# A change to a kernel

A Trainium2 kernel in raw Bass. Each change is traced through the code before it is run; then its result is given, and at the end why.

## The inputs

The reference program's inputs, by name, type and shape:

~~~text
L0_attn_x: float32 [8, 512, 128]
L0_attn_proj_mat: float32 [8, 128]
L0_attn_Wq: float32 [128, 128]
L0_attn_bq: float32 [128]
L0_attn_Wk: float32 [128, 128]
L0_attn_bk: float32 [128]
L0_attn_Wv: float32 [128, 128]
L0_attn_bv: float32 [128]
L0_attn_Wo: float32 [128, 128]
L0_attn_bo: float32 [128]
L0_ffn_W1: float32 [8, 128, 512]
L0_ffn_b1: float32 [8, 512]
L0_ffn_W2: float32 [8, 512, 128]
L0_ffn_b2: float32 [8, 128]
L0_ffn_Wr: float32 [128, 8]
L0_ffn_br: float32 [8]
~~~

## The kernel

This version passes the check below. Parts that the changes do not touch are left out, as marked.

~~~python
import math
from contextlib import ExitStack
import concourse.bass as bass
from concourse import mybir
F32 = mybir.dt.float32
U32 = mybir.dt.uint32
BF16 = mybir.dt.bfloat16
F16 = mybir.dt.float16
ALU = mybir.AluOpType
ACT = mybir.ActivationFunctionType
AX = mybir.AxisListType
P = 128
BATCH, LEN = 8, 512
LT = LEN // P
TILES = BATCH * LT
HEADS, DH = 16, 8
HG = 4
G = HEADS // HG
PADH = P // G
FEAT = 128
SPL = 3
PADW = PADH + DH
STK = SPL * SPL * DH
EXP, HID, HT = 8, 512, 4
UC = 1024
UNITS = 2 * HG * G * LEN // UC
# ... lines 27 to 33 stand in the diff
MAGIC = 12582912.0
# ... lines 35 to 37 left out
MAGIC_LAST = 0.5 - 1.0 / 256
TOPK = 2
ROWS = BATCH * LEN
REGION = ROWS + P
XW = P + 3
N_TILES = 72
UNROLL = 8
RING_X = UNROLL
QUAD = UNROLL // 2
AHEAD = 2
# ... lines 48 to 55 stand in the diff
    return sum((x in POOL_SQ) == pool for x in range(u))
def build(nc, x, proj, Wq, bq, Wk, bk, Wv, bv, Wo, bo, W1, b1, W2, b2, Wr, br,
          c_ident, c_negi, c_mask, c_iota, c_base, c_tile, c_tri, c_tok, c_pad, out):
    parts_dram = nc.dram_tensor("parts_dram", [BATCH, 2, SPL, P, LEN], BF16).ap()
    routed_dram = nc.dram_tensor("routed_dram", [(EXP + 1) * REGION, XW], F32).ap()
# ... lines 61 to 64 left out
    with ctx:
        def sb(name, shape, dt=F32):
            return ctx.enter_context(nc.sbuf_tensor(name, shape, dt))
        def sem(name):
            return ctx.enter_context(nc.semaphore(name))
        ident = sb("ident", [P, P])
# ... lines 71 to 76 left out
        wo_perm = sb("wo_perm", [P, P])
# ... lines 78 to 84 left out
        bo_bc = sb("bo_bc", [P, P])
# ... lines 86 to 92 stand in the diff
        base = sb("base", [P, EXP])
        base_0 = sb("base_0", [P, EXP])
# ... lines 95 to 100 stand in the diff
        xr_T = sb("xr_T", [P, LEN])
# ... lines 102 to 108 left out
        slot_k = sb("slot_k", [P, TOPK, LT, EXP])
# ... lines 110 to 116 stand in the diff
        warm = sb("warm", [P, LT])
        x_all = sb("x_all", [P, TILES, P])
        x_in = sb("x_in", [P, LT, P])
# ... lines 120 to 127 stand in the diff
        kvT = sb("kvT", [P, 2, FEAT])
# ... lines 129 to 134 left out
        mv = sb("mv", [P, LT, 2])
# ... lines 136 to 163 stand in the diff
        rstd_f = take(BATCH * LT).rearrange("p (r t) -> p r t", r=BATCH)
        shift_f = take(BATCH * LT).rearrange("p (r t) -> p r t", r=BATCH)
        ang = ctx.enter_context(nc.psum_tensor("ang", [P, 3, UC], F32))
        misc = ctx.enter_context(nc.psum_tensor("misc", [P, 2, 512], F32))
        banks = [ang[:, i // 2, (i % 2) * 512:(i % 2) * 512 + 512] for i in range(6)] + \
# ... lines 169 to 175 stand in the diff
            "angles", "rounded", "reduced", "sines", "sq_v", "sq_p",
            "xT_mm", "xT_ev", "q_mm", "q_ev", "k_mm", "k_ev", "v_mm", "v_ev", "split", "parts_out",
            "kvT_mm", "kvT_ev", "kv_mm", "kv_ev", "c_mm", "c_ev", "out_mm", "out_ev", "wo_mm",
# ... lines 179 to 192 stand in the diff
        block = ctx.enter_context(nc.Block())
        def wait(eng, name, per, b, off):
            sm = s[name] if isinstance(name, str) else name
            if isinstance(b, int):
                if per * b + off > 0:
                    eng.wait_ge(sm, per * b + off)
            else:
                eng.wait_ge(sm, b * per + off)
        def hold(eng, name, per, b, off):
            wait(eng, name, per, b, off)
            if not isinstance(b, int):
                eng.sem_inc(s["held"], 1)
        def back(i, r, n):
            return (i, r - n) if r >= n else (i - 1, r - n + UNROLL)
        def dense(pads):
            return pads.rearrange("p n (a w) -> p n a w", a=HG)[:, :, :, 0:DH]
        tile8 = [P, LT, EXP]
        def over(v, shape):
            return v.broadcast_to(shape)
# ... lines 212 to 227 left out
            eng.tensor_tensor(f, f, p[:, 0, :], ALU.subtract).then_inc(s["split"], 1)
            hold(eng, "split", 6, b, n + 1)
            eng.tensor_copy(p[:, 1, :], f).then_inc(s["split"], 1)
            wait(eng, "split", 6, b, n + 2)
            eng.tensor_tensor(p[:, 2, :], f, p[:, 1, :], ALU.subtract).then_inc(s["split"], 1)
# ... lines 233 to 238 left out
        def _(sp):
# ... lines 240 to 275 left out
            for dst, src in ((iota[:, :], c_iota.partition_broadcast(P)), (base[:, :], c_base.partition_broadcast(P)),
                             (base_0[:, :], c_base.partition_broadcast(P)), (tile_no[:, :], c_tile.partition_broadcast(P)),
                             (tri[:, :], c_tri), (pad_rows[:, :], c_pad)):
                sp.dma_start(dst, src).then_inc(s["wload"], 16)
# ... lines 280 to 307 stand in the diff
                    hold(sp, "y_at_ok", TOPK, i, r // QUAD + 1 - TOPK)
                    hold(sp, "xb_ok", UNROLL, i, r + 1 - RING_X)
                sp.dma_start(xg[:, r, :], routed_dram[bass.ds(row, P), :]).then_inc(x_in_sem[r], 16)
# ... lines 311 to 316 stand in the diff
            for r in range(UNROLL):
                sp.wait_ge(y_sem[r], 16 * N_TILES // UNROLL)
# ... lines 319 to 327 left out
        def _(pe):
# ... lines 329 to 352 left out
            for i in (1, 2):
                mm = pe.transpose(raw_bank[1][:, (i - 1) * P:i * P], w_raw[:, i, :], ident[:, :])
# ... lines 355 to 357 left out
            pe.wait_ge(s["negi_in"], 16)
# ... lines 359 to 365 stand in the diff
                    pe.wait_ge(s["raw_ev"], 2)
# ... lines 367 to 397 left out
            def reduce_turns(b, ph, u):
                wait(pe, "rounded", UNITS, b, u + 1)
                for t in range(2):
                    mm = pe.matmul(ang[:, slot(ph, u), t * 512:(t + 1) * 512], negi[:, :],
                                   turns[:, u % 2, t * 512:(t + 1) * 512], start=False, stop=True,
                                   skip_group_check=True)
                mm.then_inc(s["reduced"], 1)
# ... lines 405 to 451 left out
            def wo_product(b):
                wait(pe, "out_ev", 1, b, 1)
                for t in range(LT):
                    mm = pe.matmul(misc[:, 1, t * P:(t + 1) * P], outT[:, t * P:(t + 1) * P], woT[:, :],
                                   start=True, stop=True)
                mm.then_inc(s["wo_mm"], 1)
            def rows_T(b, *free):
                wait(pe, "xn_ok", 1, b, 1)
                wait(pe, *free)
                for t in range(LT):
                    mm = pe.transpose(misc[:, 1, t * P:(t + 1) * P], rows_s[:, t, 0:P], ident[:, :])
                mm.then_inc(s["xr_mm"], 1)
            def logits(b, *free):
                wait(pe, "xr_ev", 1, b, 1)
                wait(pe, *free)
                for t in range(LT):
                    mm = pe.matmul(misc[:, 1, t * EXP:(t + 1) * EXP], xr_T[:, t * P:(t + 1) * P], wr_s[:, :],
                                   start=True, stop=True)
                mm.then_inc(s["lg_mm"], 1)
            def ranks(b, *free):
                wait(pe, "picked", 1, b, 1)
                wait(pe, *free)
                o = misc[:, 1, :]
                n = LT * EXP
                pe.matmul(o[:, 0:n], tri[:, :], picks[:, :], start=True, stop=False, skip_group_check=True)
                for t in range(1, LT):
                    pe.matmul(o[:, t * EXP:n], ones_b[:, :], picks[:, 0:n - t * EXP],
                              start=False, stop=False, skip_group_check=True)
                for t in range(LT):
# ... lines 481 to 486 stand in the diff
                for u in range(UNITS):
# ... lines 488 to 493 stand in the diff
                        x_T(b + 1, *(("q_ev", 1, b, 1) if first else ("v_ev", 1, b, 1)))
# ... lines 495 to 498 left out
                    if u == 2 and not first:
                        out_product(b - 1, 3, 0)
# ... lines 501 to 516 stand in the diff
                        kv_turn(b)
# ... lines 518 to 532 left out
            first_heads(2)
# ... lines 534 to 576 stand in the diff
                mm.then_inc(s["h_t"], 1)
            def second_layer(i, r):
                wait(pe, "h_e", UNROLL, i, r + 1)
                wait(pe, "y_e", UNROLL, i, r - 1)
                for j in range(HT):
                    mm = pe.matmul(y_bank[r % 2][:, 0:P], hidT[:, r % 2, j * P:(j + 1) * P],
                                   w_now[:, r % W_RING, AT_W2 + j * P:AT_W2 + (j + 1) * P],
                                   start=(j == 0), stop=(j == HT - 1))
# ... lines 585 to 599 stand in the diff
            def out_evac(b):
                wait(act, "out_mm", HG, b, HG)
                wait(act, "c_ev", 1, b, 1)
                wait(act, "wo_mm", 1, b, 0)
                act.activation(outT[:, :], misc[:, 1, :], ACT.Identity, bias=c_sum[:, :]).then_inc(s["out_ev"], 1)
# ... lines 605 to 612 left out
            def sines(b, ph, u):
# ... lines 614 to 621 left out
                act.activation(f[:, 1, :], a, ACT.Sin, scale=TWO_PI / 2).then_inc(s["sines"], 1)
# ... lines 623 to 628 stand in the diff
                for t in range(LT):
                    ins = act.activation(rows_s[:, t, 0:P], y[:, t, :], ACT.Identity,
                                         bias=shift[:, t:t + 1], scale=rstd[:, t:t + 1])
                ins.then_inc(s["xn_ok"], 1)
            act.dma_start(ident[:, :], c_ident).then_inc(s["k_in"], 16)
            act.dma_start(x_in[:, :, :], x_rows[0]).then_inc(s["xin_in"], 16)
            for dst, src in ((bqk[0:1, :], bk.unsqueeze(0)), (bqk[1:2, :], bq.unsqueeze(0))):
# ... lines 636 to 641 stand in the diff
            proj_evac(0, 0, 1)
            proj_evac(0, 1, 0)
            act.wait_ge(s["sel_mm"], 1)
            for half in range(2):
                at = slice(half * LEN // 2, (half + 1) * LEN // 2)
                act.activation(stk[:, 0, 0, :, at], sel_out[0:STK, :, at], ACT.Copy).then_inc(s["sel_ev"], 1)
            def body(b, ph):
# ... lines 649 to 654 stand in the diff
                        normalize(b - 1)
                    if u in (6, 7) and not last:
                        proj_evac(b + 1, u - 6, 1)
                    if u == 8 and not first:
# ... lines 659 to 681 stand in the diff
                               experts[:, bass.ds(x_e, 1), :].rearrange("p a n -> p (a n)"), ACT.Copy)\
                    .then_inc(s["w_ok"], 1)
            def gates(i, q):
                at = slice(q * QUAD, (q + 1) * QUAD)
                wait(act, "gap_ok", TOPK, i, q + 1)
                wait(act, "y_e", UNROLL, i, (q - 1) * QUAD)
                act.activation(gate[:, at, :], gap[:, at, :], ACT.Sigmoid, scale=2.0).then_inc(s["gate_ok"], 1)
                wait(act, "gate_ok", TOPK, i, q + 1)
            def scale_input(i, r):
                if r % QUAD == 0:
                    gates(i, r // QUAD)
                wait(act, "xb_ok", UNROLL, i, r + 1)
                x_b = xb[:, r % W_RING, :]
# ... lines 695 to 702 stand in the diff
                        scale_input(*back(i, r, 1))
# ... lines 704 to 713 left out
        def _(dve):
            dve.memset(zero_t[:, :], 0.0).then_inc(s["consts"], 1)
            dve.memset(minus_2[:, :], -2.0)
            dve.memset(minus_half[:, :], -0.5)
# ... lines 718 to 723 stand in the diff
            def permuted(w, bank, col):
# ... lines 725 to 739 left out
            dve.tensor_scalar(bqk_t[:, :], raw_bank[0][:, P:P + 2], TURN, None, ALU.mult).then_inc(s["raw_ev"], 1)
# ... lines 741 to 819 left out
                                  over(br_bc[:, :].unsqueeze(1), tile8), ALU.add).then_inc(s["lg_ok"], 1)
# ... lines 821 to 844 left out
            def residual(b):
                wait(dve, "wo_mm", 1, b, 1)
                dve.wait_ge(s["bo_ok"], BATCH)
                dve.wait_ge(s["wload"], 16 * N_WLOADS)
                xb = x_all[:, b * LT:(b + 1) * LT, :] if isinstance(b, int) else x_all[:, bass.ds(b * LT, LT), :]
                dve.tensor_tensor(y[:, :, :], misc[:, 1, :].rearrange("p (t d) -> p t d", t=LT), xb, ALU.add)\
# ... lines 851 to 857 stand in the diff
            def body(b, ph):
                first = isinstance(b, int) and b == 0
                last = isinstance(b, int) and b == BATCH - 1
                for u in range(UNITS):
# ... lines 862 to 867 stand in the diff
                    for step, piece in (() if first else AFTER_ROUND):
# ... lines 869 to 873 left out
                        square(b, u - 2)
# ... lines 875 to 880 stand in the diff
                        late_setup()
# ... lines 882 to 892 left out
            sequences(body)
# ... lines 894 to 936 stand in the diff
                dve.tensor_copy(xgT[:, r % 2, :], xT_bank[r % 2][:, 0:P]).then_inc(s["xT_e"], 1)
            def relu(i, r):
                wait(dve, "h_t", UNROLL, i, r + 1)
# ... lines 940 to 966 left out
            def output(i, r):
                wait(dve, "y_t", UNROLL, i, r + 1)
                wait(dve, "xbg_ok", UNROLL, i, r + 1)
                wait(dve, y_sem[r], 16, i, 0)
# ... lines 971 to 982 stand in the diff
                        if r == AHEAD:
# ... lines 984 to 1003 left out
        def _(pool):
# ... lines 1005 to 1012 left out
            def rsqrt(per, n, base):
                wait(pool, "ln_aggr", per, n, base + 1)
                pool.tensor_tensor(rstd[:, :], mv[:, :, 1], eps_t[:, :], ALU.add).then_inc(s["ln_eps"], 1)
                wait(pool, "ln_eps", per, n, base + 1)
                pool.tensor_tensor(shift[:, :], zero_t[:, :], mv[:, :, 0], ALU.subtract)
                pool.tensor_tensor(rstd[:, :], rstd[:, :], half_t[:, :], ALU.pow).then_inc(s["ln_pow"], 1)
                wait(pool, "ln_pow", per, n, base + 1)
                pool.tensor_tensor(shift[:, :], shift[:, :], rstd[:, :], ALU.mult).then_inc(s["ln_shift"], 1)
# ... lines 1021 to 1055 left out
            def slots_of_picks(b):
                wait(pool, "slot_ok", 1, b, 1)
# ... lines 1058 to 1077 stand in the diff
                wait(pool, "y_e", UNROLL, i, r + 1 - W_RING)
                pool.tensor_tensor(xb[:, r % W_RING, :], xg[:, r % RING_X, 0:P], w_now[:, r % W_RING, AT_B2:AT_B1],
# ... lines 1080 to 1086 stand in the diff
                        hold(pool, "y_e", UNROLL, j, q + 1)
# ... lines 1088 to 1134 left out
~~~

## The check

Each version is built for the chip and then run in the instruction-level simulator with its race detector on. The run must end, and the outputs must be finite and agree with the reference within bounds. A version can fail by a data race, a semaphore race, a deadlock, NaN or inf, wrong values, a read of memory that it has not written, or a refusal by the build. The simulator fills memory that was never written with NaN and refuses most reads of bytes that still belong to an earlier tile.

## Change 1, to the kernel above

~~~diff
--- before.py
+++ after.py
@@ -27,7 +27,7 @@
 HALF = UNITS // 2
 RING = 3
 KV_STEP = [4, 5, 6, 7, 8, 9, 10, 11]
-N_WLOADS = 14
+N_WLOADS = 12
 N_SETUP = 8
 POOL_SQ = (1, 3, 4, 6, 8, 10, 12)
 TURN = 1.0 / (2.0 * math.pi * math.sqrt(DH))
@@ -48,8 +48,11 @@
 SEND_LAG = 3
 AT_W2, AT_B2, AT_B1 = HID, 2 * HID, 2 * HID + P
 WROW = AT_B1 + HT
-EARLY = HG * G * LEN // 2 // WROW
 W_RING = 4
+EARLY_TILES = 40
+EARLY_BATCHES = 6
+BIAS_E = EXP // 2
+ADDS_ON_DVE = 24
 def slot(phase, u):
     return (UNITS * phase + u) % RING
 def before(u, pool):
@@ -86,7 +89,6 @@
         pr = sb("pr", [STK, 3, FEAT])
         prb = sb("prb", [STK, 3, FEAT], BF16)
         proj_stk = sb("proj_stk", [STK, FEAT], BF16)
-        sel = sb("sel", [P, SPL, G, STK], BF16)
         wr_s = sb("wr_s", [P, EXP])
         br_bc = sb("br_bc", [P, EXP])
         iota = sb("iota", [P, EXP])
@@ -95,6 +97,7 @@
         tile_no = sb("tile_no", [P, N_TILES])
         tri = sb("tri", [P, P], F16)
         ones_b = sb("ones_b", [P, P], F16)
+        part_32 = sb("part_32", [P, 1])
         pad_rows = sb("pad_rows", [P, XW])
         rows_s = sb("rows_s", [P, LT, XW])
         ends_u = sb("ends_u", [P, EXP], U32)
@@ -110,7 +113,6 @@
         slots = sb("slots", [P, TOPK, LT], U32)
         b1_raw = sb("b1_raw", [EXP * HT, P])
         b1_s = sb("b1_s", [P, EXP * HT])
-        b2_s = sb("b2_s", [EXP, P])
         eps_t = sb("eps_t", [P, LT])
         half_t = sb("half_t", [P, LT])
         zero_t = sb("zero_t", [P, LT])
@@ -120,8 +122,10 @@
         xT = sb("xT", [P, LEN])
         qk_f = sb("qk_f", [P, 2, LEN])
         parts = sb("parts", [P, 2, SPL, LEN], BF16)
-        weights_mem = sb("weights_mem", [P, EXP * WROW])
-        stk = weights_mem[0:STK, 0:HG * G * LEN].bitcast(BF16).rearrange("p (s a g n) -> p s a g n", s=2, a=HG, g=G)
+        stk = sb("stk", [STK, 2, HG, G, LEN], BF16)
+        experts = sb("experts", [P, EXP, WROW])
+        n_sel = SPL * G * STK
+        sel = experts[:, 0, 0:n_sel // 2].bitcast(BF16).rearrange("p (i g r) -> p i g r", i=SPL, g=G)
         v_pad = sb("v_pad", [P, LT, G, HG * PADW])
         turns = sb("turns", [P, 2, UC], F16)
         feats = sb("feats", [P, HALF, 2, UC])
@@ -136,28 +140,35 @@
         rstd = sb("rstd", [P, LT])
         shift = sb("shift", [P, LT])
         fflat = feats[:, :, :, :].rearrange("p a b c -> p (a b c)")
-        experts = weights_mem[:, :].rearrange("p (e n) -> p e n", e=EXP)
         free_at = [0]
         def take(n):
             free_at[0] += n
             return fflat[:, free_at[0] - n:free_at[0]]
+        fflat_early = HALF // 2 * 2 * UC
         w_now = take(W_RING * WROW).rearrange("p (r n) -> p r n", r=W_RING)
         xg = take(RING_X * XW).rearrange("p (r n) -> p r n", r=RING_X)
         xb = take(W_RING * P).rearrange("p (r n) -> p r n", r=W_RING)
         xgT = take(2 * P).rearrange("p (r n) -> p r n", r=2)
         hidT = take(2 * HID).rearrange("p (r n) -> p r n", r=2)
-        y_row = take(UNROLL * P).rearrange("p (r n) -> p r n", r=UNROLL)
         first_pick = take(UNROLL).rearrange("p (r n) -> p r n", r=UNROLL)
         spare = take(UNROLL).rearrange("p (r n) -> p r n", r=UNROLL)
         gap = take(UNROLL).rearrange("p (r n) -> p r n", r=UNROLL)
         gate = take(UNROLL).rearrange("p (r n) -> p r n", r=UNROLL)
         y_at = take(UNROLL).rearrange("p (r n) -> p r n", r=UNROLL).bitcast(U32)
-        ended = take(N_TILES * EXP).rearrange("p (i e) -> p i e", i=N_TILES)
+        assert free_at[0] <= fflat_early
+        y_row = take(UNROLL * P).rearrange("p (r n) -> p r n", r=UNROLL)
         assert free_at[0] >= BATCH * TOPK * LEN
-        tiles_f = take(4 * EXP).rearrange("p (k e) -> p k e", k=4)
-        tab_f = take(6 * N_TILES).rearrange("p (k i) -> p k i", k=6)
-        tab_row = take(N_TILES).bitcast(U32)
-        tab_e = take(N_TILES).bitcast(U32)
+        tflat = qk_f[:, :, :].rearrange("p s n -> p (s n)")
+        table_at = [0]
+        def cut(n):
+            table_at[0] += n
+            return tflat[:, table_at[0] - n:table_at[0]]
+        ended = cut(EARLY_TILES * EXP).rearrange("p (i e) -> p i e", i=EARLY_TILES)
+        tiles_f = cut(8 * EXP).rearrange("p (k e) -> p k e", k=8)
+        e_f, start_f, row_f = (cut(EARLY_TILES) for _ in range(3))
+        e_w, spare_f = (cut(N_TILES) for _ in range(2))
+        tab_row, tab_e = (cut(N_TILES).bitcast(U32) for _ in range(2))
+        bias_part = (xT[:, :], x_in[:, :, :].rearrange("p t d -> p (t d)"))
         y_back = fflat[:, 0:BATCH * TOPK * LEN].rearrange("p (r k t d) -> p r k t d", r=BATCH, k=TOPK, t=LT)
         stats_f = take(BATCH * LT * 6).rearrange("p (r t n) -> p r t n", r=BATCH, t=LT)
         mv_f = take(BATCH * LT * 2).rearrange("p (r t n) -> p r t n", r=BATCH, t=LT)
@@ -169,7 +180,7 @@
                 [misc[:, i, :] for i in range(2)]
         raw_bank = banks[4:6]
         sel_out = ang[:, 1:3, :].rearrange("p s (g n) -> p (s g) n", n=LEN)
-        xT_bank, h_bank, y_bank = banks[0:2], banks[2:4], banks[6:8]
+        xT_bank, h_bank, y_bank = banks[0:2], banks[2:4], banks[4:6]
         s = {n: sem(n) for n in (
             "k_in", "qv_in", "bias_in", "proj_in", "negi_in", "late_in", "wload", "xload", "xin_in", "v_zero", "consts",
             "raw_T", "raw_ev", "pad_ok", "setup", "sel_0", "sel_ok", "sel_mm", "sel_ev",
@@ -179,14 +190,13 @@
             "y_ok", "bo_ok", "ln_stat", "ln_aggr", "ln_eps", "ln_pow", "ln_shift", "xn_ok", "xr_mm", "xr_ev",
             "lg_mm", "lg_ok", "top_ok", "idx_ok", "no_ok", "off_ok", "hot_ok", "picked", "meta", "rk_mm", "slot_ok", "based",
             "slotk_ok", "slots_ok", "scattered", "pads_at", "pads_in", "rt", "tab_ok",
-            "w1_in", "b1_mm", "b1_ok", "b2_mm", "b2_ok", "gap_ok", "gate_ok", "xbg_ok",
+            "w1_in", "w2_in", "b1_in", "b2_in", "b1_mm", "b1_ok", "bp_mm", "bp_ev", "b2_mm", "b2_ok", "gap_ok", "gate_ok", "xbg_ok",
             "xT_t", "xT_e", "h_t", "h_e", "y_t", "y_e", "w_ok", "xb_ok", "pick1", "pick2", "y_at_ok",
             "sum2", "fin_stat", "fin_aggr", "fin_eps", "fin_rstd", "fin_shift", "stored",
             "fin_ok",
             "held",
         )}
         stk_in = [[sem(f"stk_in{side}{g}") for g in range(HG)] for side in range(2)]
-        w2_in = [sem(f"w2_in{part}") for part in range(2)]
         x_in_sem = [sem(f"x_tile_in{r}") for r in range(RING_X)]
         y_sem = [sem(f"y_sent{r}") for r in range(UNROLL)]
         y_in_sem = [sem(f"y_in{r}") for r in range(BATCH)]
@@ -280,28 +290,29 @@
             own = c_tok.rearrange("(q t) s c -> s q t c", t=LT)
             for q in range(LT):
                 sp.dma_start(rows_s[q * P // LT:(q + 1) * P // LT, :, P:P + 2], own[q]).then_inc(s["wload"], 16)
-            sp.dma_start(b1_raw[:, :], b1.rearrange("e (j p) -> (e j) p", p=P)).then_inc(s["wload"], 16)
-            sp.dma_start(b2_s[:, :], b2).then_inc(s["wload"], 16)
+            def load_second(lo, hi):
+                for x_e in range(lo, hi):
+                    sp.dma_start(experts[:, x_e, AT_W2:AT_B2].rearrange("p (j d) -> p j d", j=HT),
+                                 W2[x_e].rearrange("(j p) d -> p j d", p=P)).then_inc(s["w2_in"], 16)
+            def load_first(lo, hi):
+                sp.dma_start(experts[:, lo:hi, 0:HID], W1[lo:hi].rearrange("e d h -> d e h")).then_inc(s["w1_in"], 16)
             for b in range(1, BATCH - 1):
                 load_x(b + 1)
                 stack(b)
+                if b == 1:
+                    load_second(0, BIAS_E)
+                    sp.dma_start(experts[:, :, AT_B2:AT_B1], b2.unsqueeze(0).broadcast_to([P, EXP, P]))\
+                        .then_inc(s["b2_in"], 16)
+                if b == 2:
+                    load_second(BIAS_E, EXP)
+                if b in (3, 4):
+                    load_first((b - 3) * BIAS_E, (b - 2) * BIAS_E)
             stack(BATCH - 1)
             sp.dma_start(routed_dram[EXP * REGION:EXP * REGION + P, :], pad_rows[:, :]).then_inc(s["pads_in"], 16)
-            for part, (lo, hi) in enumerate(((0, EARLY), (EARLY, EXP))):
-                sp.wait_ge(s["angles"], UNITS * (BATCH - 1) + HALF * (part + 1))
-                for x_e in range(lo, hi):
-                    sp.dma_start(experts[:, x_e, AT_W2:AT_B2].rearrange("p (j d) -> p j d", j=HT),
-                                 W2[x_e].rearrange("(j p) d -> p j d", p=P)).then_inc(w2_in[part], 16)
-                sp.dma_start(experts[:, lo:hi, 0:HID], W1[lo:hi].rearrange("e d h -> d e h")).then_inc(s["w1_in"], 16)
-            sp.wait_ge(s["pads_at"], 1)
-            ends = nc.values_load_multi_w_load_instructions(
-                ends_u[0:1, :], engines=[mybir.EngineType.SP], min_val=0, max_val=EXP * REGION - P)[1]
-            for end in ends:
-                sp.dma_start(routed_dram[bass.ds(end, P), :], pad_rows[:, :]).then_inc(s["pads_in"], 16)
             sp.wait_ge(s["tab_ok"], 2)
             rows = entries(mybir.EngineType.SP, tab_row, 0, (EXP + 1) * REGION - P)
-            sp.wait_ge(s["scattered"], 16 * TOPK * TILES)
-            sp.wait_ge(s["pads_in"], 16 * (EXP + 1))
+            sp.wait_ge(s["scattered"], 16 * TOPK * LT * EARLY_BATCHES)
+            sp.wait_ge(s["out_mm"], HG * (BATCH - 1) + HG // 2)
             def load_tile(i, r, row):
                 if i:
                     hold(sp, "xT_t", UNROLL, i, r + 1 - RING_X)
@@ -311,6 +322,15 @@
             for r in range(UNROLL):
                 load_tile(0, r, rows[r])
             for i in range(1, N_TILES // UNROLL):
+                if i == EARLY_TILES // UNROLL:
+                    sp.wait_ge(s["pads_at"], 1)
+                    ends = nc.values_load_multi_w_load_instructions(
+                        ends_u[0:1, :], engines=[mybir.EngineType.SP], min_val=0, max_val=EXP * REGION - P)[1]
+                    for end in ends:
+                        sp.dma_start(routed_dram[bass.ds(end, P), :], pad_rows[:, :]).then_inc(s["pads_in"], 16)
+                    sp.wait_ge(s["tab_ok"], 4)
+                    sp.wait_ge(s["scattered"], 16 * TOPK * TILES)
+                    sp.wait_ge(s["pads_in"], 16 * (EXP + 1))
                 rows = entries(mybir.EngineType.SP, tab_row, i, (EXP + 1) * REGION - P)
                 for r in range(UNROLL):
                     load_tile(i, r, rows[r])
@@ -359,7 +379,10 @@
             def wo_turn():
                 pe.wait_ge(s["pad_ok"], 2)
                 pe.wait_ge(s["xT_ev"], 2)
-                pe.transpose(misc[:, 0, 0:P], wo_perm[:, :], ident[:, :]).then_inc(s["raw_T"], 1)
+                pe.transpose(misc[:, 0, 0:P], wo_perm[:, :], ident[:, :])
+                pe.wait_ge(s["b1_in"], 16)
+                pe.transpose(misc[:, 0, P:P + EXP * HT], b1_raw[:, :], ident[0:EXP * HT, 0:EXP * HT])\
+                    .then_inc(s["raw_T"], 1)
             def first_heads(i):
                 if i == 0:
                     pe.wait_ge(s["sel_ok"], 1)
@@ -481,6 +504,23 @@
                     mm = pe.matmul(o[:, n:n + EXP], ones_b[:, :], picks[:, t * EXP:(t + 1) * EXP],
                                    start=False, stop=(t == LT - 1), skip_group_check=True)
                 mm.then_inc(s["rk_mm"], 1)
+            def bias_partial(h, *free):
+                pe.wait_ge(s["w2_in"], 16 * EXP)
+                pe.wait_ge(s["b1_ok"], 1)
+                wait(pe, *free)
+                for x_e in range(h * BIAS_E, (h + 1) * BIAS_E):
+                    at = (x_e % BIAS_E) * P
+                    for j in range(HT):
+                        b1_col = b1_s[:, x_e * HT + j:x_e * HT + j + 1]
+                        mm = pe.matmul(misc[32 * j:32 * j + 32, 0, at:at + P], b1_col.broadcast_to([P, 32]),
+                                       experts[:, x_e, AT_W2 + j * P:AT_W2 + (j + 1) * P],
+                                       start=True, stop=True, skip_group_check=True)
+                mm.then_inc(s["bp_mm"], 1)
+            def bias_final(h, *free):
+                pe.wait_ge(s["bp_ev"], h + 1)
+                wait(pe, *free)
+                pe.matmul(misc[:, 1, :], part_32[:, :].broadcast_to([P, P]), bias_part[h], start=True, stop=True)\
+                    .then_inc(s["b2_mm"], 1)
             def body(b, ph):
                 first = isinstance(b, int) and b == 0
                 last = isinstance(b, int) and b == BATCH - 1
@@ -488,6 +528,8 @@
                     angles(b, ph, u)
                     if not (first and u == 0):
                         reduce_turns(b, ph, u - 1)
+                    if last and u in (0, 2):
+                        bias_partial(u // 2, *(("v_ev", 1, b, 1) if u == 0 else ("bp_ev", 1, 0, 1)))
                     if u == 0 and not first:
                         out_product(b - 1, 2, 0)
                     if u == 1 and not last:
@@ -501,16 +543,18 @@
                     if u == 3 and not first:
                         out_product(b - 1, 3, 1)
                     if u in KV_STEP:
-                        kv_product(b, KV_STEP.index(u), *(("raw_ev", 1, b, 3) if first else ("v_ev", 1, b, 1) if last
+                        kv_product(b, KV_STEP.index(u), *(("raw_ev", 1, b, 3) if first else ("bp_ev", 1, 0, 2) if last
                                                              else ("xT_ev", 1, b, 2)))
                     if u == 4 and not first:
                         wo_product(b - 1)
+                    if last and u in (6, 7):
+                        bias_final(u - 6, *(("y_ok", 1, b, 0) if u == 6 else ("b2_ok", 1, 0, 1)))
                     if u == 6 and not last:
                         project(0, 1, b + 1, *(("v_ev", 1, b, 1) if first else ("y_ok", 1, b, 0)))
                     if u == 7 and not last:
                         project(1, 1, b + 1, "k_ev", 1, b, 2)
                     if u == 8 and not first:
-                        rows_T(b - 1, *(("y_ok", 1, b, 0) if last else ("q_ev", 1, b, 2)))
+                        rows_T(b - 1, *(("b2_ok", 1, 0, 2) if last else ("q_ev", 1, b, 2)))
                     if u == 9 and not first:
                         logits(b - 1, "xr_ev", 1, b, 0)
                     if u == 12:
@@ -534,43 +578,18 @@
             pe.wait_ge(s["setup"], N_SETUP)
             sequences(body)
             e = BATCH
-            reduce_turns(e, e % RING, -1)
-            for hg in (2, 3):
-                for a in range(2):
-                    out_product(e - 1, hg, a)
-            wo_product(e - 1)
-            def expert_biases(lo, hi):
-                if lo == 0:
-                    pe.wait_ge(s["sines"], UNITS * BATCH)
-                    pe.transpose(banks[5][:, 0:EXP * HT], b1_raw[:, :], ident[0:EXP * HT, 0:EXP * HT])\
-                        .then_inc(s["b1_mm"], 1)
-                    pe.wait_ge(s["b1_ok"], 1)
-                for x_e in range(lo, hi):
-                    if x_e in (0, EARLY):
-                        part = (0, EARLY).index(x_e)
-                        pe.wait_ge(w2_in[part], 16 * (EARLY, EXP - EARLY)[part])
-                    o = banks[3 + x_e // 4][:, (x_e % 4) * P:(x_e % 4 + 1) * P]
-                    pe.matmul(o, ident[0:EXP, x_e:x_e + 1].broadcast_to([EXP, P]), b2_s[:, :],
-                              start=True, stop=False)
-                    for j in range(HT):
-                        mm = pe.matmul(o, b1_s[:, x_e * HT + j:x_e * HT + j + 1].broadcast_to([P, P]),
-                                       experts[:, x_e, AT_W2 + j * P:AT_W2 + (j + 1) * P],
-                                       start=False, stop=(j == HT - 1))
-                mm.then_inc(s["b2_mm"], 1)
-            expert_biases(0, EXP // 2)
-            rows_T(e - 1, "y_ok", 1, e, 0)
-            logits(e - 1, "xr_ev", 1, e, 0)
-            ranks(e - 1, "lg_ok", 1, e, 0)
-            expert_biases(EXP // 2, EXP)
-            pe.wait_ge(s["based"], BATCH)
             def x_turn(i, r):
                 wait(pe, x_in_sem[r % RING_X], 16, i, 16 * (r // RING_X) + 16)
                 wait(pe, "xT_e", UNROLL, i, r - 1)
+                if i == 0 and r < 2:
+                    pe.wait_ge(s["sines"], UNITS * BATCH - 1)
                 pe.transpose(xT_bank[r % 2][:, 0:P], xg[:, r % RING_X, 0:P], ident[:, :]).then_inc(s["xT_t"], 1)
             def first_layer(i, r):
                 wait(pe, "xT_e", UNROLL, i, r + 1)
                 wait(pe, "w_ok", UNROLL, i, r + 1)
                 wait(pe, "h_e", UNROLL, i, r - 1)
+                if i == 0 and r < 2:
+                    pe.wait_ge(s["sines"], UNITS * BATCH)
                 for j in range(HT):
                     mm = pe.matmul(h_bank[r % 2][:, j * P:(j + 1) * P], w_now[:, r % W_RING, j * P:(j + 1) * P],
                                    xgT[:, r % 2, :], start=True, stop=True)
@@ -585,15 +604,29 @@
                 mm.then_inc(s["y_t"], 1)
             def steps(i, head, tail):
                 for r in range(UNROLL):
+                    n = UNROLL * i + r
                     if not tail:
                         first_layer(i, r)
+                    if n == 0:
+                        wo_product(e - 1)
+                    if n == 6:
+                        rows_T(e - 1, "y_ok", 1, e, 0)
+                    if n == 8:
+                        logits(e - 1, "xr_ev", 1, e, 0)
+                    if n == 14:
+                        ranks(e - 1, "lg_ok", 1, e, 0)
                     if not (head and r < 1) and not (tail and r > 0):
                         second_layer(*back(i, r, 1))
                     if not tail and not (r >= UNROLL - 2 and isinstance(i, int)
                                          and i == N_TILES // UNROLL - 1):
                         x_turn(i, r + 2)
+            reduce_turns(e, e % RING, -1)
+            out_product(e - 1, 2, 0)
+            out_product(e - 1, 2, 1)
             x_turn(0, 0)
             x_turn(0, 1)
+            out_product(e - 1, 3, 0)
+            out_product(e - 1, 3, 1)
             tile_steps(steps)
         @block.scalar
         def _(act):
@@ -623,6 +656,10 @@
             def rows_evac(b):
                 wait(act, "xr_mm", 1, b, 1)
                 act.activation(xr_T[:, :], misc[:, 1, :], ACT.Copy).then_inc(s["xr_ev"], 1)
+            def bias_evac(h):
+                act.wait_ge(s["bp_mm"], h + 1)
+                act.wait_ge(s["v_mm"], BATCH)
+                act.activation(bias_part[h], misc[:, 0, :], ACT.Copy).then_inc(s["bp_ev"], 1)
             def normalize(b):
                 wait(act, "ln_shift", 1, b, 1)
                 wait(act, "scattered", 16 * TOPK * LT, b, 0)
@@ -636,6 +673,7 @@
                 act.dma_start(dst, src).then_inc(s["bias_in"], 16)
             act.dma_start(mask[:, :], c_mask).then_inc(s["proj_in"], 16)
             act.dma_start(negi[:, :], c_negi).then_inc(s["negi_in"], 16)
+            act.dma_start(b1_raw[:, :], b1.rearrange("e (j p) -> (e j) p", p=P)).then_inc(s["b1_in"], 16)
             act.wait_ge(s["consts"], 1)
             act.activation(warm[:, :], zero_t[:, :], ACT.Sin)
             act.wait_ge(s["raw_ev"], 1)
@@ -649,6 +687,8 @@
                 first = isinstance(b, int) and b == 0
                 last = isinstance(b, int) and b == BATCH - 1
                 for u in range(UNITS):
+                    if last and u in (1, 3):
+                        bias_evac(u // 2)
                     if u == 3 and not first:
                         out_evac(b - 1)
                     if u == 7 and not first:
@@ -659,23 +699,11 @@
                         rows_evac(b - 1)
                     sines(b, ph, u)
             sequences(body)
-            out_evac(BATCH - 1)
-            act.wait_ge(s["b1_mm"], 1)
-            b1_T = banks[5][:, 0:EXP * HT]
-            act.activation(experts[:, :, AT_B1:WROW], b1_T.rearrange("p (e j) -> p e j", e=EXP), ACT.Copy,
-                           scale=-1.0)
-            act.activation(b1_s[:, :], b1_T, ACT.Copy).then_inc(s["b1_ok"], 1)
-            normalize(BATCH - 1)
-            rows_evac(BATCH - 1)
             act.activation(warm[:, :], zero_t[:, :], ACT.Sigmoid)
-            for h in range(2):
-                act.wait_ge(s["b2_mm"], h + 1)
-                act.activation(experts[:, h * EXP // 2:(h + 1) * EXP // 2, AT_B2:AT_B1],
-                               banks[3 + h].rearrange("p (e d) -> p e d", e=EXP // 2), ACT.Copy)\
-                    .then_inc(s["b2_ok"], 1)
             act.wait_ge(s["w1_in"], 32)
             act.wait_ge(s["b2_ok"], 2)
             act.wait_ge(s["tab_ok"], 2)
+            act.wait_ge(s["out_mm"], HG * (BATCH - 1) + HG // 2)
             def weights(i, r, x_e):
                 wait(act, "y_e", UNROLL, i, r + 1 - W_RING)
                 act.activation(w_now[:, r % W_RING, :],
@@ -695,8 +723,17 @@
                 act.activation(x_b, x_b, ACT.Copy, scale=gate[:, r, :]).then_inc(s["xbg_ok"], 1)
             def steps(i, head, tail):
                 if not tail:
+                    if i == EARLY_TILES // UNROLL:
+                        act.wait_ge(s["tab_ok"], 4)
                     x_e = entries(mybir.EngineType.Activation, tab_e, i, EXP - 1)
                 for r in range(UNROLL):
+                    n = UNROLL * i + r
+                    if n == 1:
+                        out_evac(BATCH - 1)
+                    if n == 4:
+                        normalize(BATCH - 1)
+                    if n == 7:
+                        rows_evac(BATCH - 1)
                     if not tail:
                         weights(i, r, x_e[r])
                     if not (head and r < 1) and not (tail and r > 0):
@@ -718,6 +755,7 @@
             dve.memset(eps_t[:, :], EPS)
             dve.memset(ones_b[:, :], 1.0)
             dve.memset(half_t[:, :], -0.5)
+            dve.memset(part_32[:, :], 1.0 / 32)
             def x_evac(b):
                 wait(dve, "xT_mm", 1, b, 1)
                 dve.tensor_copy(xT[:, :], misc[:, 0, :]).then_inc(s["xT_ev"], 1)
@@ -851,7 +889,91 @@
                     .then_inc(s["y_ok"], 1)
             def wo_evac():
                 dve.wait_ge(s["raw_T"], 3)
+                b1_T = misc[:, 0, P:P + EXP * HT]
+                dve.tensor_copy(b1_s[:, :], b1_T)
+                dve.tensor_scalar(experts[:, :, AT_B1:WROW], b1_T.rearrange("p (e j) -> p e j", e=EXP), -1.0, None,
+                                  ALU.mult).then_inc(s["b1_ok"], 1)
                 dve.tensor_copy(woT[:, :], misc[:, 0, 0:P]).then_inc(s["raw_ev"], 1)
+            def bias_add(h):
+                dve.wait_ge(s["b2_mm"], h + 1)
+                dve.wait_ge(s["b2_in"], 16)
+                b2_h = experts[:, h * BIAS_E:(h + 1) * BIAS_E, AT_B2:AT_B1]
+                dve.tensor_tensor(b2_h, misc[:, 1, :].rearrange("p (e d) -> p e d", e=BIAS_E), b2_h, ALU.add)\
+                    .then_inc(s["b2_ok"], 1)
+            n_rt = [0]
+            def rchain(ins):
+                n_rt[0] += 1
+                ins.then_inc(s["rt"], 1)
+                dve.wait_ge(s["rt"], n_rt[0])
+            cnt, full, cum_a, cum_b, used, whole, gain, first_at = (tiles_f[:, k, :] for k in range(8))
+            late_n = N_TILES - EARLY_TILES
+            def counted(bias):
+                rchain(dve.tensor_tensor(cnt, base[:, :], base_0[:, :], ALU.subtract))
+                rchain(dve.tensor_scalar(cnt, cnt, 1.0 / P, bias, ALU.mult, ALU.add))
+                rchain(dve.tensor_scalar(whole, cnt, MAGIC, -MAGIC, ALU.add, ALU.add))
+            def summed(src, a, b):
+                for dst, prev, d in ((a, src, 1), (b, a, 2), (a, b, 4)):
+                    dve.tensor_copy(dst[:, 0:d], prev[:, 0:d])
+                    rchain(dve.tensor_tensor(dst[:, d:EXP], prev[:, d:EXP], prev[:, 0:EXP - d], ALU.add))
+            def ended_by(n, ends):
+                cube = [P, n, EXP]
+                rchain(dve.tensor_tensor(ended[:, 0:n, :], over(tile_no[:, 0:n].unsqueeze(2), cube),
+                                         over(ends.unsqueeze(1), cube), ALU.is_ge))
+            def begun(n, steps):
+                cube = [P, n, EXP]
+                rchain(dve.tensor_reduce(e_f[:, 0:n], ended[:, 0:n, :], AX.X, ALU.add))
+                rchain(dve.tensor_tensor(ended[:, 0:n, :], ended[:, 0:n, :], over(steps.unsqueeze(1), cube), ALU.mult))
+                rchain(dve.tensor_reduce(start_f[:, 0:n], ended[:, 0:n, :], AX.X, ALU.add))
+            def early_counts(b):
+                dve.wait_ge(s["split"], 6 * BATCH)
+                dve.wait_ge(s["based"], EARLY_BATCHES)
+                counted(-MAGIC_LAST)
+                dve.tensor_copy(full, whole)
+                summed(whole, cum_a, cum_b)
+            def early_ends(b):
+                ended_by(EARLY_TILES, cum_a)
+                rchain(dve.tensor_tensor(used, full, cum_a, ALU.subtract))
+                rchain(dve.tensor_scalar(used, used, float(EARLY_TILES), 0.0, ALU.add, ALU.max))
+                rchain(dve.tensor_tensor(used, used, full, ALU.min))
+            def early_starts(b):
+                begun(EARLY_TILES, full)
+                rchain(dve.tensor_scalar(spare_f, tile_no[:, :], float(P), None, ALU.mult))
+            def early_table(b):
+                n = EARLY_TILES
+                rchain(dve.tensor_tensor(start_f, tile_no[:, 0:n], start_f, ALU.subtract))
+                rchain(dve.tensor_scalar(start_f, start_f, float(P), None, ALU.mult))
+                rchain(dve.scalar_tensor_tensor(out=row_f, in0=e_f, scalar=float(REGION), in1=start_f,
+                                                op0=ALU.mult, op1=ALU.add))
+                dve.tensor_copy(e_w[:, 0:n], e_f)
+                dve.tensor_copy(tab_row[:, 0:n], row_f).then_inc(s["tab_ok"], 1)
+                dve.tensor_copy(tab_e[:, 0:n], e_f).then_inc(s["tab_ok"], 1)
+            def late_counts():
+                dve.wait_ge(s["based"], BATCH)
+                dve.tensor_copy(ends_u[:, :], base[:, :]).then_inc(s["pads_at"], 1)
+                counted(MAGIC_LAST)
+                rchain(dve.tensor_tensor(full, whole, used, ALU.subtract))
+                dve.tensor_copy(gain, whole)
+                rchain(dve.tensor_tensor(gain[:, 0:EXP - 1], whole[:, 0:EXP - 1], used[:, 1:EXP], ALU.subtract))
+                summed(full, cum_a, cum_b)
+            def late_ends():
+                ended_by(late_n, cum_a)
+                rchain(dve.tensor_scalar(first_at, used, float(P), None, ALU.mult))
+            def late_starts():
+                begun(late_n, gain)
+            def late_table():
+                n = late_n
+                e_l, s_l, r_l, in_use = e_f[:, 0:n], start_f[:, 0:n], row_f[:, 0:n], ended[:, 0:n, 0]
+                rchain(dve.tensor_tensor(s_l, tile_no[:, 0:n], s_l, ALU.subtract))
+                rchain(dve.tensor_scalar(s_l, s_l, float(P), first_at[:, 0:1], ALU.mult, ALU.add))
+                rchain(dve.tensor_scalar(in_use, e_l, float(EXP), None, ALU.is_lt))
+                rchain(dve.tensor_tensor(s_l, s_l, in_use, ALU.mult))
+                rchain(dve.scalar_tensor_tensor(out=r_l, in0=e_l, scalar=float(REGION), in1=s_l,
+                                                op0=ALU.mult, op1=ALU.add))
+                rchain(dve.tensor_scalar(e_w[:, EARLY_TILES:N_TILES], e_l, float(EXP - 1), None, ALU.min))
+                dve.tensor_copy(tab_row[:, EARLY_TILES:N_TILES], r_l).then_inc(s["tab_ok"], 1)
+                dve.tensor_copy(tab_e[:, EARLY_TILES:N_TILES], e_w[:, EARLY_TILES:N_TILES]).then_inc(s["tab_ok"], 1)
+            EARLY_TABLE = ((0, early_counts), (1, early_ends), (2, early_starts), (3, early_table))
+            LAST_ROUND = ((7, bias_add), (8, bias_add))
             BEFORE_ROUND = ((6, moments), (10, take_logits), (13, move_base))
             AFTER_ROUND = ((5, residual), (10, largest))
             AFTER_SQUARE = ((5, statistics), (10, which), (12, take_ranks), (13, slot_numbers))
@@ -862,6 +984,9 @@
                     for step, piece in (() if first else BEFORE_ROUND):
                         if u == step:
                             piece(b - 1)
+                    for step, piece in (LAST_ROUND if last else ()):
+                        if u == step:
+                            piece(u - LAST_ROUND[0][0])
                     round_turns(b, ph, u)
                     if u == 11:
                         kvT_evac(b)
@@ -875,6 +1000,9 @@
                     for step, piece in (() if first else AFTER_SQUARE):
                         if u == step:
                             piece(b - 1)
+                    for step, piece in (EARLY_TABLE if last else ()):
+                        if u == step:
+                            piece(b)
                     if u == 1 and not last:
                         x_evac(b + 1)
                     if first and u == 1:
@@ -894,43 +1022,9 @@
             e = BATCH
             square(e, -2)
             square(e, -1)
-            for piece in (residual, statistics, moments, take_logits, largest, which, take_ranks, move_base,
-                          slot_numbers):
-                piece(e - 1)
-            n_rt = [0]
-            def rchain(ins):
-                n_rt[0] += 1
-                ins.then_inc(s["rt"], 1)
-                dve.wait_ge(s["rt"], n_rt[0])
-            dve.wait_ge(s["based"], BATCH)
-            dve.wait_ge(s["out_ev"], BATCH)
-            cnt, full, cum_a, cum_b = (tiles_f[:, k, :] for k in range(4))
-            dve.tensor_copy(ends_u[:, :], base[:, :]).then_inc(s["pads_at"], 1)
-            rchain(dve.tensor_tensor(cnt, base[:, :], base_0[:, :], ALU.subtract))
-            rchain(dve.tensor_scalar(cnt, cnt, 1.0 / P, MAGIC_LAST, ALU.mult, ALU.add))
-            rchain(dve.tensor_scalar(full, cnt, MAGIC, -MAGIC, ALU.add, ALU.add))
-            src, dst = full, cum_a
-            for d in (1, 2, 4):
-                dve.tensor_copy(dst[:, 0:d], src[:, 0:d])
-                rchain(dve.tensor_tensor(dst[:, d:EXP], src[:, d:EXP], src[:, 0:EXP - d], ALU.add))
-                src, dst = dst, (cum_b if dst is cum_a else cum_a)
-            cube = [P, N_TILES, EXP]
-            rchain(dve.tensor_tensor(ended, over(tile_no[:, :].unsqueeze(2), cube), over(src.unsqueeze(1), cube),
-                                     ALU.is_ge))
-            e_f, start_f, in_use, e_w, row_f, spare_f = (tab_f[:, k, :] for k in range(6))
-            rchain(dve.tensor_scalar(spare_f, tile_no[:, :], float(P), None, ALU.mult))
-            rchain(dve.tensor_reduce(e_f, ended, AX.X, ALU.add))
-            rchain(dve.tensor_tensor(ended, ended, over(full.unsqueeze(1), cube), ALU.mult))
-            rchain(dve.tensor_reduce(start_f, ended, AX.X, ALU.add))
-            rchain(dve.tensor_tensor(start_f, tile_no[:, :], start_f, ALU.subtract))
-            rchain(dve.tensor_scalar(in_use, e_f, float(EXP), float(P), ALU.is_lt, ALU.mult))
-            rchain(dve.tensor_tensor(start_f, start_f, in_use, ALU.mult))
-            rchain(dve.scalar_tensor_tensor(out=row_f, in0=e_f, scalar=float(REGION), in1=start_f,
-                                            op0=ALU.mult, op1=ALU.add))
-            rchain(dve.tensor_scalar(e_w, e_f, float(EXP - 1), None, ALU.min))
-            dve.tensor_copy(tab_row, row_f).then_inc(s["tab_ok"], 1)
-            dve.tensor_copy(tab_e, e_w).then_inc(s["tab_ok"], 1)
-            dve.wait_ge(s["tab_ok"], 2)
+            LAST_PIECES = ((0, residual), (1, statistics), (2, moments), (9, take_logits), (10, largest), (11, which),
+                           (15, take_ranks), (16, move_base), (17, slot_numbers))
+            LATE_TABLE = ((18, late_counts), (20, late_ends), (22, late_starts), (24, late_table))
             def x_evac_tile(i, r):
                 wait(dve, "xT_t", UNROLL, i, r + 1)
                 wait(dve, "h_t", UNROLL, i, r - 1)
@@ -971,12 +1065,27 @@
                 dve.scalar_tensor_tensor(out=y_row[:, r, :], in0=y_bank[r % 2][:, 0:P], scalar=gate[:, r, :],
                                          in1=xb[:, r % W_RING, :], op0=ALU.mult, op1=ALU.add)\
                     .then_inc(s["y_e"], 1)
+            def add_input(i, r):
+                wait(dve, x_in_sem[r % RING_X], 16, i, 16)
+                wait(dve, "w_ok", UNROLL, i, r + 1)
+                wait(dve, "y_e", UNROLL, i, r + 1 - W_RING)
+                dve.tensor_tensor(xb[:, r % W_RING, :], xg[:, r % RING_X, 0:P], w_now[:, r % W_RING, AT_B2:AT_B1],
+                                  ALU.add).then_inc(s["xb_ok"], 1)
             def steps(i, head, tail):
                 for r in range(UNROLL):
+                    n = UNROLL * i + r
+                    if n < ADDS_ON_DVE:
+                        add_input(i, r)
                     if not tail:
                         relu(i, r)
                     if not (head and r < 1) and not (tail and r > 0):
                         output(*back(i, r, 1))
+                    for step, piece in LAST_PIECES:
+                        if n == step:
+                            piece(e - 1)
+                    for step, piece in LATE_TABLE:
+                        if n == step:
+                            piece()
                     if not tail:
                         if not (r >= UNROLL - 2 and isinstance(i, int) and i == N_TILES // UNROLL - 1):
                             x_evac_tile(*((i, r + 2) if r < UNROLL - 2 else (i + 1, r + 2 - UNROLL)))
@@ -1058,20 +1167,15 @@
                 for k in range(TOPK):
                     ins = pool.tensor_tensor(slot_k[:, k, :, :], hot[:, k, :, :], slot_m[:, :, :], ALU.mult)
                 ins.then_inc(s["slotk_ok"], 1)
-            def send_rows(b, k):
+            def send_rows(b, k, tiles=range(LT)):
                 hold(pool, "slots_ok", 1, b, 1)
                 hold(pool, "meta", 1, b, 1)
-                for t in range(LT):
+                for t in tiles:
                     pool.indirect_dma_start(routed_dram, bass.IndirectOffsetOnAxis(slots[:, k, t:t + 1], 0),
                                             rows_s[:, t, :], None).then_inc(s["scattered"], 16)
             sequences(body)
             square(BATCH, -2)
             square(BATCH, -1)
-            rsqrt(1, BATCH - 1, 0)
-            chosen(BATCH - 1)
-            slots_of_picks(BATCH - 1)
-            for k in range(TOPK):
-                send_rows(BATCH - 1, k)
             def add_input(i, r):
                 wait(pool, x_in_sem[r % RING_X], 16, i, 16)
                 wait(pool, "w_ok", UNROLL, i, r + 1)
@@ -1080,7 +1184,16 @@
                                    ALU.add).then_inc(s["xb_ok"], 1)
             def steps(i, head, tail):
                 for r in range(UNROLL):
-                    if not tail:
+                    n = UNROLL * i + r
+                    if n == 3:
+                        rsqrt(1, BATCH - 1, 0)
+                    if n == 13:
+                        chosen(BATCH - 1)
+                    if n == 17:
+                        slots_of_picks(BATCH - 1)
+                    if 19 <= n < 19 + TOPK * LT:
+                        send_rows(BATCH - 1, (n - 19) // LT, ((n - 19) % LT,))
+                    if not tail and n >= ADDS_ON_DVE:
                         add_input(i, r)
                     if not (head and r < SEND_LAG) and not (tail and r >= SEND_LAG):
                         j, q = back(i, r, SEND_LAG)
~~~

### Trace

1. Hunks, in order.
- `N_WLOADS` goes from 14 to 12. New constants are `EARLY_TILES = 40`, `EARLY_BATCHES = 6`, `BIAS_E = EXP // 2`, `ADDS_ON_DVE = 24`.
- `sel` and `b2_s` lose their tensors. `stk` and `experts` become separate, and `sel` is a view of `experts[:, 0, 0:432]`.
- The `feats` overlay is re-cut, the tables move into `qk_f`, and `bias_part` reuses `xT` and `x_in`.
- `y_bank` moves from banks 6:8 to 4:6.
- New semaphores are `w2_in`, `b1_in`, `b2_in`, `bp_mm`, `bp_ev`.
- SP loads weights earlier, then tiles after `tab_ok` 2 and `scattered` 768; the late waits sit at trip 5.
- PE gains `bias_partial` and `bias_final`, and the last batch's routing moves into the tile steps.
- ACT gains `bias_evac`, and its routing pieces move to n = 1, 4, 7.
- DVE gains `bias_add`, an early and a late table, and `add_input` for n < 24.
- Pool runs its last routing at n = 3, 13, 17, 19 to 26, and `add_input` only for n >= 24.

2. Load counts. The two removed loads, `b1_raw` and `b2_s`, are the ones that incremented `wload`, so 12 agrees. `b1_raw` now signals `b1_in`, which PE waits on. `w2_in` is awaited only at its full 16*8, and `w1_in` receives 2*16 = 32, which ACT waits on.

3. Overlay sizes. `w_now` 4624, `xg` 1048, `xb` 512, `xgT` 256, `hidT` 1024 and five times 8 give 7504, under 8192. `y_row` ends at 8528, above the asserted 8192. The `qk_f` cuts are 320+64+120+144+144 = 792 of 1024 floats. `sel` takes 3*4*72/2 = 432 floats, below `AT_W2` = 512, so only `load_first` at b = 3 covers it. The SBUF total cannot be formed from the printed lines.

4. Is `feats` free when tiles land? SP and ACT wait `out_mm` >= 4*7+2 = 30, so head groups 0 and 1 of batch 7 are finished, which are feature units 0 to 3, or 8192 floats. `y_row` crosses into unit 4, yet it is written only after `y_t`, and PE issues that after `out_product(e - 1, 3, 1)`. The queue order on PE closes it.

5. Do the tile banks collide with the last angles? For b = 7, ph = 1: unit 14 has slot 30%3 = 0, unit 15 slot 1, unit 13 slot 2. `x_turn` writes slot 0 after `sines` >= 127, and `first_layer` writes slot 1 after 128. `y_bank` is slot 2, already drained. The Trainium skill's PSUM page forbids two engines in one bank and quadrant at once; these waits separate them.

6. Bias arithmetic. `misc[32 * j:32 * j + 32, 0, ...]` takes M = 32 outputs at start partitions 0, 32, 64, 96, legal column tiles. Each quadrant holds 32 equal copies of the part j, and `part_32` = 1/32 summed over 128 partitions gives the sum over j. Bank 1 passes from `y_ok` >= 7 to `b2_mm` 1, `b2_ok` 1, `b2_mm` 2, `b2_ok` 2, then `rows_T`. `bias_add` precedes `round_turns` in units 7 and 8, so PE is not held by its own later work. The placement of `v_ev` in DVE is left out.

7. Early table. Six batches give 6144 picks; the remainders sum to at most 896, so full tiles number at least 41, enough for 40. `-MAGIC_LAST` rounds down: remainder 127 gives k+0.496, remainder 0 gives k-0.496. `summed` ends in `cum_a`. `based` >= 6 holds at unit 0, since `move_base(5)` ran in body 6. `scattered` >= 768 cannot be met by batch 6 because `normalize(6)` itself waits for 768.

8. Interleaved routing, looking for a cycle. PE n=0 `wo_product` waits `out_ev` from ACT n=1, which needs only `weights(0,0)` before it. DVE n=0 `residual` needs that product. Pool n=3 `rsqrt` needs DVE n=2, ACT n=4 `normalize` needs Pool n=3, PE n=6 needs ACT n=4, ACT n=7 needs PE n=6. Each edge points back. Late table at 24, SP needing it at tile 40: no cycle. `tile_steps` is left out, so whether i is static cannot be read.

9. `xb_ok` across the hand-over. DVE's `add_input` increments it for tiles 0 to 23, Pool's from tile 24 on, and ACT's `scale_input` waits `wait(act, "xb_ok", UNROLL, i, r + 1)`, a bare count. The question is whether Pool's add 24 is ordered after DVE's add 23.
- Pool's add 24 waits `x_in_sem[0]` >= 64, `w_ok` >= 25, and `y_e` >= 24+1-4 = 21.
- `y_e` 21 is DVE's `output` of tile 20, issued in DVE's n = 21. Add 22 opens n = 22 and add 23 opens n = 23.
- `w_ok` 25 is ACT's `weights` for tile 24, which waits `y_e` >= 21 and follows `scale_input` of tile 22 (ACT n = 23). That one waits `xb_ok` >= 23, so add 22 is ordered.
- `scale_input` of tile 23 comes after `weights` of tile 24 within ACT's n = 24, so it gives no order for add 23.
- Pool's preceding send at n = 23 handles tile 20 and needs `y_e` >= 21.
- SP's load of tile 24 needs `xT_t` and `xb_ok` >= 17.
Nothing orders add 23 before add 24.

10. Following it. With `xb_ok` at 23, Pool's add 24 can raise it to 24 while DVE is still in n = 22, in `output` of tile 21 and then `late_ends`, a waited chain placed just before add 23. ACT's wait for 24, meant for tile 23, then passes on Pool's increment and scales `xb[:, 3, :]` before DVE has written it. That wait can be met by either engine's increment. The `xb` data race is its consequence.

11. Weighing. Sizes, banks, bias sums and the early table close. The fault is the shared `xb_ok` at the change from DVE to Pool at tile 24: the increments are unordered and the wait counts only their sum. It does not rest on a hidden line beyond the ordinary tile order. A semaphore race at this wait is forecast, met before the data race behind it; a detector that sees only the realised order could let it go.

Verdict before the run: it fails with a semaphore race (chance of passing: 27 in 100).

### Result

The version failed with a data race.

~~~text
RaceCondition: Single-core race (core 0)
WRITE(qk_f) without proper synchronization with prior op WRITE(qk_f) which is DVE instruction #592, but this WRITE is only synchronized with DVE instructions through #591.
Prior Instruction I-9187 : DVE TensorCopy wait:S[rt]>=21 out=[dt.float32@qk_f_set+368:[[1024, 128], [1, 8]]] in=[dt.float32@qk_f_set+360:[[1024, 128], [1, 8]]] 
Current Instruction I-9188 : DVE TensorTensor out=[dt.float32@qk_f_set+368:[[1024, 128], [1, 7]]] in=[dt.float32@qk_f_set+360:[[1024, 128], [1, 7]], dt.float32@qk_f_set+353:[[1024, 128], [1, 7]]] op=AluOpType.subtract  update:S[rt]++1
~~~

## Trying a fix

The message names two writes of one buffer by DVE. In `qk_f`, `tiles_f` starts at 320, so 352 is `used`, 360 `whole` and 368 `gain`. DVE #592 is `dve.tensor_copy(gain, whole)` in the new `late_counts`; its `rt` >= 21 is the wait after the `full` subtraction. The current subtraction rewrites `gain[:, 0:EXP - 1]`, with DVE known finished only through #591. Program order does not complete the copy first. The copy must be waited for, so it joins `rchain`; the copies in `summed` write columns disjoint from the next write. Trace step 9 found a separate open hand-over of `xb_ok`, not reached by this message: nothing orders Pool's increment 25 after DVE's 24th. Pool therefore waits for 24 before its first add.

~~~diff
--- before.py
+++ after.py
@@ -953,5 +953,5 @@
                 counted(MAGIC_LAST)
                 rchain(dve.tensor_tensor(full, whole, used, ALU.subtract))
-                dve.tensor_copy(gain, whole)
+                rchain(dve.tensor_copy(gain, whole))
                 rchain(dve.tensor_tensor(gain[:, 0:EXP - 1], whole[:, 0:EXP - 1], used[:, 1:EXP], ALU.subtract))
                 summed(full, cum_a, cum_b)
@@ -1194,4 +1194,6 @@
                     if 19 <= n < 19 + TOPK * LT:
                         send_rows(BATCH - 1, (n - 19) // LT, ((n - 19) % LT,))
+                    if n == ADDS_ON_DVE:
+                        pool.wait_ge(s["xb_ok"], ADDS_ON_DVE)
                     if not tail and n >= ADDS_ON_DVE:
                         add_input(i, r)
~~~

The chained copy finishes before the overlapping subtraction; `rchain` counts its own increments, so later counts shift together. Pool's wait orders its first `xb_ok` increment after all 24 of DVE. DVE's add 23 needs only `w_ok` 24, `y_e` 20 and its own earlier steps, whose Pool inputs are likely complete before Pool's step 24, so no cycle is seen. The late table, late scatters and the load at trip 5 have not been exercised, and left-out lines may hide another race. Chance of passing: 66 in 100.

The patched version passed the check.

The run confirms that the patched version passes; it was not run on a chip. Waiting for the eight-column copy cures the reported fault; copying just the last column would have needed no added wait. Pool's wait gives up the overlap of its first add with DVE's last. No run tested that hunk alone. The forecast's "needs only `w_ok` 24, `y_e` 20" omits `x_in_sem[7]` >= 48. Calling Pool's inputs "likely complete" guesses at left-out lines.

## Why change 1 failed

The rule comes from the message: a DVE write over an earlier DVE write needs that instruction's completion covered by a wait or an explicit drain, and program order does not count. Before the change no line was exposed to it here: there was no `gain`, and the single table's bare copies wrote columns that the next write left alone.

For a chip the case is unclear. The Trainium skill's VectorE page measures stale reads after a same-engine write, a different case.

The trace in hindsight. No step examined the writes in `late_counts`. Step 7 ran the early table only, step 8 placed the late one among the waits, and step 11 closed the early table alone. Step 8's "Each edge points back" does not fit its first edge, since PE's n = 0 waits for ACT's n = 1; ACT has only `weights(0,0)` before that piece, so no cycle follows. Step 10 named the wrong piece: `LATE_TABLE` runs `late_ends` at n = 20, and the chain in n = 22, before add 23, is `late_starts`. Both are waited throughout, while `late_counts` has bare copies among its waited instructions.

Step 9's fault was not shown by the failing run, which stopped at n = 18 (in trip 2), before the hand-over at tile 24. From the printed waits it holds: nothing seen orders DVE's add 23 before Pool's add 24 on `xb_ok`. The patched version supplies that order with Pool's wait for `ADDS_ON_DVE`. Step 11's forecast and the verdict, a semaphore race at that wait, were wrong about what the run would report, because the data race at n = 18 comes first.

To carry over. Where a change adds a chain on VectorE with waits built into a helper, list the instructions that bypass the helper and compare their output columns with the outputs and the inputs of every later instruction up to the first wait that covers them.
